# A change to a kernel

A Trainium2 kernel in raw Bass. Each change is traced through the code before it is run; then its result is given, and at the end why.

## The inputs

From the reference program:

~~~python
kernel_name = 'mk_prb_d1_jaxref_r8_9ae71d'
_drawn_inputs = setup_inputs
def setup_inputs(seed: int=0):
    np.random.seed(seed)
    _w = jnp.asarray
    def _L0_attn_setup():
        import jax, jax.numpy as jnp
        import numpy as np
        IN_DIM = 128
        OUT_DIM = 128
        key = jax.random.key(seed)
        ks = jax.random.split(key, 7)
        B, S = (4, 256)
        x = jax.random.normal(ks[0], (B, S, IN_DIM), dtype=jnp.float32)
        s = 1.0 / np.sqrt(IN_DIM)
        Wk = jax.random.uniform(ks[1], (OUT_DIM, IN_DIM), minval=-s, maxval=s, dtype=jnp.float32)
        Wq = jax.random.uniform(ks[2], (OUT_DIM, IN_DIM), minval=-s, maxval=s, dtype=jnp.float32)
        Wv = jax.random.uniform(ks[3], (OUT_DIM, IN_DIM), minval=-s, maxval=s, dtype=jnp.float32)
        bk = jax.random.uniform(ks[4], (OUT_DIM,), minval=-s, maxval=s, dtype=jnp.float32)
        bq = jax.random.uniform(ks[5], (OUT_DIM,), minval=-s, maxval=s, dtype=jnp.float32)
        bv = jax.random.uniform(ks[6], (OUT_DIM,), minval=-s, maxval=s, dtype=jnp.float32)
        return {'x': x, 'Wk': Wk, 'bk': bk, 'Wq': Wq, 'bq': bq, 'Wv': Wv, 'bv': bv}
    _L0_attn_in = _L0_attn_setup()
    def _L0_ffn_setup():
        import jax, jax.numpy as jnp
        import numpy as np
        D_MODEL = 128
        D_HIDDEN = 512
        NUM_BANKS = 16
        NUM_SELECTED = 2
        key = jax.random.key(seed)
        ks = jax.random.split(key, 7)
        s = 0.02
        return {'tensor': jax.random.normal(ks[0], (4, 128, D_MODEL), dtype=jnp.float32), 'Wr': jax.random.normal(ks[1], (D_MODEL, NUM_BANKS), dtype=jnp.float32) * s, 'br': jnp.zeros((NUM_BANKS,), dtype=jnp.float32), 'W1': jax.random.normal(ks[2], (NUM_BANKS, D_MODEL, D_HIDDEN), dtype=jnp.float32) * s, 'b1': jnp.zeros((NUM_BANKS, D_HIDDEN), dtype=jnp.float32), 'W2': jax.random.normal(ks[3], (NUM_BANKS, D_HIDDEN, D_MODEL), dtype=jnp.float32) * s, 'b2': jnp.zeros((NUM_BANKS, D_MODEL), dtype=jnp.float32)}
    _L0_ffn_in = _L0_ffn_setup()
    _d = {'L0_attn_x': _L0_attn_in['x'], 'L0_attn_Wk': _L0_attn_in['Wk'], 'L0_attn_bk': _L0_attn_in['bk'], 'L0_attn_Wq': _L0_attn_in['Wq'], 'L0_attn_bq': _L0_attn_in['bq'], 'L0_attn_Wv': _L0_attn_in['Wv'], 'L0_attn_bv': _L0_attn_in['bv'], 'L0_ffn_Wr': _L0_ffn_in['Wr'], 'L0_ffn_br': _L0_ffn_in['br'], 'L0_ffn_W1': _L0_ffn_in['W1'], 'L0_ffn_b1': _L0_ffn_in['b1'], 'L0_ffn_W2': _L0_ffn_in['W2'], 'L0_ffn_b2': _L0_ffn_in['b2']}
    _x0 = _d['L0_attn_x']
    _d['L0_attn_x'] = jax.random.normal(jax.random.fold_in(jax.random.key(seed), 1), (2, 1024, 128), dtype=_x0.dtype)
    del _x0
    return _d
def setup_inputs(seed=0):
    import zlib
    import numpy as np
    out = dict(_drawn_inputs(seed))
    spreads = {'L0_ffn_br': (0.0, 0.617), 'L0_ffn_b1': (0.0, 0.8), 'L0_ffn_b2': (0.0, 0.621)}
    factors = {'L0_attn_bk': 64.0,
     'L0_attn_bq': 30.672,
     'L0_ffn_Wr': 3.811,
     'L0_ffn_W1': 7.095,
     'L0_ffn_W2': 5.466,
     'L0_attn_Wq': 3.09}
    for name, (base, spread) in spreads.items():
        noise = np.random.default_rng([zlib.crc32(name.encode()), seed]).standard_normal(out[name].shape)
        drawn = base * np.exp(spread * noise) if base else spread * noise
        out[name] = jnp.asarray(drawn.astype(out[name].dtype))
    for name, factor in factors.items():
        out[name] = (out[name] * factor).astype(out[name].dtype)
    return out
~~~

## The kernel

This version passes the check below.

~~~python
from contextlib import ExitStack
import concourse.bass as bass
from concourse import mybir
ALU = mybir.AluOpType
ACT = mybir.ActivationFunctionType
AX = mybir.AxisListType
F32 = mybir.dt.float32
F16 = mybir.dt.float16
BF16 = mybir.dt.bfloat16
I32 = mybir.dt.int32
U32 = mybir.dt.uint32
P = 128
HUGE = 3.0e38
def attention_and_top2_experts(nc, x, Wk, bk, Wq, bq, Wv, bv, Wr, br, W1, b1, W2, b2, out):
    B, S, D = x.shape
    E = Wr.shape[1]
    HID = W1.shape[2]
    K = 2
    NT = B * S // P
    TB = S // P
    NCH = HID // P
    TILES = K * NT + E - 1
    EPS = 1e-5
    SCALE = float(D) ** -0.5
    G = 4
    NG = NT // G
    TOP = 8
    assert D == P and HID == NCH * P and E <= P
    ROW = D + 2
    TILE_COLS = TILES + 1
    LOST = 1 << 20
    WG = 4
    NW = E // WG
    NHB, NYB, NXS, NPB = 3, 6, 3, 4
    XG = [0, 4, 12, 24, TILES]
    IDS = 12
    NYL = 8
    TYL = NT // NYL
    WARM_UP = 14
    LATE = 3
    NBL = 4
    slots_dram = nc.dram_tensor("slots_dram", (P * TILES, ROW), I32).ap()
    pairs_dram = nc.dram_tensor("pairs_dram", (NT * P * K, D), F32).ap()
    with ExitStack() as ctx:
        def sb(name, shape, dt):
            return ctx.enter_context(nc.sbuf_tensor(name, shape, dt))
        def sem(name):
            return ctx.enter_context(nc.semaphore(name))
        xin = sb("xin", [P, NT, D], F32)
        rows = sb("rows", [P, NT, ROW], F32)
        xT = sb("xT", [P, NT * P], F32)
        qT = sb("qT", [P, NT * P], F32)
        kT = sb("kT", [P, NT * P], F32)
        v = sb("v", [P, NT, D], F32)
        w1 = sb("w1", [P, E, HID], F32)
        w1hi = sb("w1hi", [P, E, HID], F16)
        w2 = sb("w2", [P, E, HID], F32)
        probs = sb("probs", [P, 2, S], F32)
        probsT = [sb(f"probsT{n}", [P, 2, G * P], F32) for n in range(2)]
        b2t = sb("b2t", [P, E, D], F32)
        ybuf = sb("ybuf", [P, NYB, D], F32)
        wr = sb("wr", [P, E], F32)
        brb = sb("brb", [P, E], F32)
        bqk = sb("bqk", [P, 2], F32)
        bvb = sb("bvb", [P, D], F32)
        b1rows = sb("b1rows", [P, HID], F32)
        b1raw = sb("b1raw", [P, NCH, TILES + 1], F32)
        b1t = sb("b1t", [P, NCH, TILES + 1], F32)
        onehot = sb("onehot", [P, TILES + 1], F32)
        mv = sb("mv", [P, NT, 2], F32)
        std = sb("std", [P, NT], F32)
        rstd = sb("rstd", [P, NT], F32)
        nbias = sb("nbias", [P, NT], F32)
        epsc = sb("epsc", [P, 1], F32)
        ident = sb("ident", [P, P], F32)
        causal = sb("causal", [P, S], BF16)
        ones = sb("ones", [P, P], F32)
        tileno = sb("tileno", [P, 1], F32)
        tileno_i = sb("tileno_i", [P, 1], I32)
        expert_no = sb("expert_no", [P, E], F32)
        expert_no_i = sb("expert_no_i", [P, E], I32)
        top = sb("top", [P, NT, TOP], F32)
        slotrow = sb("slotrow", [P, K, NT], I32)
        tiles_of = sb("tiles_of", [P, 2, E], F32)
        cum = sb("cum", [P, E], F32)
        start = sb("start", [P, E], F32)
        base = sb("base", [P, E], F32)
        past = sb("past", [P, E], F32)
        expertf = sb("expertf", [P, 1], F32)
        own = sb("own", [P, E], F32)
        ownt = sb("ownt", [P, E], F32)
        spread = sb("spread", [P, TILE_COLS], F32)
        erow = sb("erow", [P, TILE_COLS], I32)
        second = sb("second", [P, TILE_COLS], I32)
        pair = sb("pair", [P, TILE_COLS], I32)
        factor_of = sb("factor_of", [P, 1], F32)
        cf = sb("cf", [P, TILE_COLS], F32)
        sumsq = sb("sumsq", [P, E], F32)
        floored = sb("floored", [P, E], F32)
        expo = sb("expo", [P, E], I32)
        expo2 = sb("expo2", [P, E], I32)
        pw = sb("pw", [P, E], I32)
        wscale = sb("wscale", [P, E], F32)
        gate = sb("gate", [P, K, NT], F32)
        gap = sb("gap", [P, NT], F32)
        exsum = sb("exsum", [P, NT], F32)
        negm = sb("negm", [P, NT], F32)
        rsum = sb("rsum", [P, NT], F32)
        rinv = sb("rinv", [P, NT], F32)
        slots = sb("slots", [P, TILES, ROW], F32)
        slots_i = slots[:, :, :].rearrange("p t c -> p (t c)").bitcast(I32).rearrange("p (t c) -> p t c", t=TILES)
        flat_slots = slots[:, :, :].rearrange("p t c -> p (t c)")
        pairs = flat_slots[:, 0:NT * K * D].rearrange("p (t k d) -> p t k d", k=K, d=D)
        rows_i = rows[:, :, :].rearrange("p t c -> p (t c)").bitcast(I32).rearrange("p (t c) -> p t c", t=NT)
        taken = [0]
        def early(n):
            a = taken[0]
            taken[0] += n
            assert taken[0] <= TILES * ROW
            return flat_slots[:, a:a + n]
        def early_f16(n):
            return early(n // 2).bitcast(F16)
        blank = early(NBL * ROW).rearrange("p (n c) -> p n c", c=ROW)
        stats = early(NT * 6).rearrange("p (t c) -> p t c", t=NT)
        before = early_f16(P)
        ones16 = early_f16(P)
        wqkv = early(3 * D).rearrange("p (n d) -> p n d", n=3)
        wqkvT = early(3 * D).rearrange("p (n d) -> p n d", n=3)
        lg = early(NT * E).rearrange("p (t e) -> p t e", e=E)
        pick = early(NT * TOP).bitcast(U32).rearrange("p (t n) -> p t n", n=TOP)
        pickf = early(NT * K).rearrange("p (t k) -> p t k", k=K)
        oh = early(K * NT * E).rearrange("p (k t e) -> p k t e", k=K, e=E)
        at = early(K * NT * E).rearrange("p (k t e) -> p k t e", k=K, e=E)
        pos = early(NT * E).rearrange("p (t e) -> p t e", e=E)
        keep = early_f16(E * NT).rearrange("p (e t) -> p e t", e=E)
        chosen = early_f16(E * NT).rearrange("p (e t) -> p e t", e=E)
        sofar = early_f16(E * NT).rearrange("p (e t) -> p e t", e=E)
        ex = early(NT * E).rearrange("p (t e) -> p t e", e=E)
        hid_w, xslot_w = NHB * HID, NXS * D
        assert hid_w + xslot_w <= NT * P
        hid = xT[:, 0:hid_w].rearrange("p (s h) -> p s h", s=NHB)
        xslot = xT[:, hid_w:hid_w + xslot_w].bitcast(F16).rearrange("p (s a d) -> p s a d", s=NXS, a=2)
        w1lo = w1[:, :, :].rearrange("p e h -> p (e h)").bitcast(F16).rearrange("p (e h) -> p e h", e=2 * E)
        pS = [ctx.enter_context(nc.psum_tensor(f"pS{n}", [P, 1024], F32)) for n in range(2)]
        pT = [ctx.enter_context(nc.psum_tensor(f"pT{n}", [P, 512], F32)) for n in range(2)]
        pO = [ctx.enter_context(nc.psum_tensor(f"pO{n}", [P, 512], F32)) for n in range(2)]
        def pA(n):
            return pS[n % 4 // 2][:, 512 * (n % 2):512 * (n % 2) + 512]
        x_in = [sem(f"x_in{g}") for g in range(NG)]
        router_in = sem("router_in")
        proj_in = sem("proj_in")
        bias_in = sem("bias_in")
        b1_in = sem("b1_in")
        b2_in = sem("b2_in")
        w1_in = [sem(f"w1_in{n}") for n in range(NW)]
        w2_in = [sem(f"w2_in{n}") for n in range(NW)]
        blank_sent = sem("blank_sent")
        rows_sent = sem("rows_sent")
        slots_in = [sem(f"slots_in{n}") for n in range(len(XG) - 1)]
        y_sent = [sem(f"y_sent{n}") for n in range(NYB)]
        pairs_in = [sem(f"pairs_in{n}") for n in range(NYL)]
        out_sent = sem("out_sent")
        ident_made = sem("ident_made")
        blank_made = sem("blank_made")
        consts = sem("consts")
        pool_step = sem("pool_step")
        dve_step = sem("dve_step")
        wT_done = sem("wT_done")
        wT_copied = sem("wT_copied")
        var_done = sem("var_done")
        std_done = sem("std_done")
        nbias_done = sem("nbias_done")
        xn_done = sem("xn_done")
        xT_done = sem("xT_done")
        xT_copied = sem("xT_copied")
        logits_done = sem("logits_done")
        lg_done = sem("lg_done")
        sofar_done = sem("sofar_done")
        ranks_done = sem("ranks_done")
        slotrow_done = sem("slotrow_done")
        spread_done = sem("spread_done")
        erow_made = sem("erow_made")
        erow_done = sem("erow_done")
        gap_done = sem("gap_done")
        ex_done = sem("ex_done")
        gates_done = sem("gates_done")
        proj_done = sem("proj_done")
        qk_copied = sem("qk_copied")
        v_copied = sem("v_copied")
        sq_done = sem("sq_done")
        onehot_done = sem("onehot_done")
        b1_made = sem("b1_made")
        b1_read = sem("b1_read")
        sums_done = sem("sums_done")
        scale_done = sem("scale_done")
        whi_done = sem("whi_done")
        wlo_done = sem("wlo_done")
        factor_done = sem("factor_done")
        cf_made = sem("cf_made")
        cf_done = sem("cf_done")
        s_done = sem("s_done")
        max_done = sem("max_done")
        exp_done = sem("exp_done")
        pt_done = sem("pt_done")
        pt_act = sem("pt_act")
        pt_dve = sem("pt_dve")
        rinv_done = sem("rinv_done")
        o_done = sem("o_done")
        o_read = sem("o_read")
        pair_done = sem("pair_done")
        xs_done = sem("xs_done")
        xs_lo = sem("xs_lo")
        l1_done = sem("l1_done")
        relu_done = sem("relu_done")
        l2_done = sem("l2_done")
        y_done = sem("y_done")
        res_done = sem("res_done")
        x_v = x.rearrange("b (t p) d -> p (b t) d", p=P)
        out_v = out.rearrange("b (t p) d -> p (b t) d", p=P)
        slots_v = slots_dram.rearrange("(t p) c -> p t c", p=P)
        blank_v = slots_dram.rearrange("(p t) c -> p t c", p=P)
        pairs_v = pairs_dram.rearrange("(t p k) d -> p t k d", p=P, k=K)
        w1_v = W1.rearrange("e d h -> d e h")
        w2_v = W2.rearrange("e (p c) m -> p e (c m)", p=P)
        block = ctx.enter_context(nc.Block())
        def groups_until(t):
            return sum(-(-(u % TB + 1) // G) for u in range(t))
        def chunk_of(j):
            return [n for n, a in enumerate(XG) if a <= j][-1]
        SQUARES = {0: (7,), 1: (8,), 2: (9,), 3: (10,), 4: (11,), 5: (12,), 6: (13,), 7: (14,), 8: (15,)}
        SCALES = {1: (0,), 3: (1,), 6: (2,), 10: (3,)}
        HIGH = {2: (0,), 3: (1,), 4: (2,), 5: (3,), 6: (4, 5), 7: (6, 7), 10: (8,), 11: (9,), 12: (10,)}
        HIGH_LATE = {0: (11,), 2: (12,), 4: (13,), 6: (14,), 8: (15,)}
        LOW = {3: (0,), 4: (1,), 5: (2,), 6: (3,), 7: (4, 5), 8: (6,), 9: (7,), 11: (8,), 12: (9,)}
        LOW_LATE = {0: (10,), 1: (11,), 3: (12,), 5: (13,), 7: (14,), 9: (15,)}
        @block.sync
        def _(sp):
            def load_x(g):
                sp.dma_start(xin[:, G * g:G * g + G, :], x_v[:, G * g:G * g + G, :]).then_inc(x_in[g], 16)
            load_x(0)
            load_x(1)
            sp.dma_start(wr[:, :], Wr).then_inc(router_in, 16)
            load_x(2)
            sp.dma_start(brb[:, :], br.rearrange("(a e) -> a e", a=1).broadcast_to([P, E])).then_inc(router_in, 16)
            load_x(3)
            for n, w in enumerate((Wq, Wk, Wv)):
                sp.dma_start(wqkv[:, n, :], w).then_inc(proj_in, 16)
            sp.dma_start(bqk[:, 0:1], bq.rearrange("(p a) -> p a", a=1)).then_inc(proj_in, 16)
            sp.dma_start(bqk[:, 1:2], bk.rearrange("(p a) -> p a", a=1)).then_inc(proj_in, 16)
            sp.dma_start(b1rows[0:E, :], b1).then_inc(b1_in, 16)
            sp.wait_ge(blank_made, 1)
            whole = TILES // NBL * NBL
            blank_i = blank.bitcast(I32)
            sp.dma_start(blank_v[:, 0:whole, :].rearrange("p (m n) c -> p m (n c)", n=NBL),
                         blank_i.rearrange("p n c -> p (n c)")[:, None, :].broadcast_to([P, TILES // NBL, NBL * ROW])
                         ).then_inc(blank_sent, 16)
            sp.dma_start(blank_v[:, whole:TILES, :], blank_i[:, 0:TILES - whole, :]).then_inc(blank_sent, 16)
            sp.dma_start(bvb[:, :], bv.rearrange("(a d) -> a d", a=1).broadcast_to([P, D])).then_inc(bias_in, 16)
            for n in range(NW):
                here = slice(WG * n, WG * n + WG)
                sp.dma_start(w1[:, here, :], w1_v[:, here, :]).then_inc(w1_in[n], 16)
            sp.dma_start(b2t[:, :, :], b2.rearrange("(a e) d -> a e d", a=1).broadcast_to([P, E, D])).then_inc(b2_in, 16)
            for n in range(NW):
                here = slice(WG * n, WG * n + WG)
                sp.dma_start(w2[:, here, :], w2_v[:, here, :]).then_inc(w2_in[n], 16)
            sp.wait_ge(proj_done, 3 * NG)
            sp.wait_ge(gates_done, 1)
            sp.wait_ge(rows_sent, 16 * K * NT)
            for n, (a, z) in enumerate(zip(XG, XG[1:])):
                sp.dma_start(slots_i[:, a:z, :], slots_v[:, a:z, :]).then_inc(slots_in[n], 16)
            for n in range(NYB):
                sp.wait_ge(y_sent[n], 16 * len(range(n, TILES, NYB)))
            for n in range(NYL):
                sp.dma_start(pairs[:, TYL * n:TYL * n + TYL, :, :],
                             pairs_v[:, TYL * n:TYL * n + TYL, :, :]).then_inc(pairs_in[n], 16)
            for n in range(NYL):
                sp.wait_ge(res_done, n + 1)
                sp.dma_start(out_v[:, TYL * n:TYL * n + TYL, :], xin[:, TYL * n:TYL * n + TYL, :]).then_inc(out_sent, 16)
            sp.wait_ge(out_sent, 16 * NYL)
        @block.gpsimd
        def _(pool):
            made = [0]
            def step(ins):
                made[0] += 1
                ins.then_inc(pool_step, 1)
                pool.wait_ge(pool_step, made[0])
            pool.memset(epsc[:, :], EPS)
            pool.memset(blank, 0.0)
            step(pool.memset(ident[:, :], 0.0))
            pool.affine_select(out=ident[:, :], in_=ident[:, :], compare_op=ALU.not_equal, fill=1.0,
                               base=0, pattern=[[-1, P]], channel_multiplier=1).then_inc(ident_made, 1)
            pool.iota(blank.bitcast(I32)[:, :, D:D + 1], pattern=[[0, NBL], [0, 1]], base=LOST,
                      channel_multiplier=0).then_inc(blank_made, 1)
            pool.iota(rows_i[:, :, D:D + 1], pattern=[[K * P, NT], [0, 1]], base=0, channel_multiplier=K)
            step(pool.iota(expert_no_i[:, :], pattern=[[1, E]], base=0, channel_multiplier=0))
            pool.tensor_copy(expert_no[:, :], expert_no_i[:, :])
            pool.memset(ones[:, :], 1.0)
            pool.memset(keep[:, :, 1:NT], 1.0)
            pool.memset(keep[:, :, 0:1], 0.0)
            pool.memset(ones16[:, :], 1.0 / P)
            step(pool.memset(before[:, :], 1.0))
            pool.affine_select(out=before[:, :], in_=before[:, :], compare_op=ALU.is_gt, fill=0.0,
                               base=0, pattern=[[1, P]], channel_multiplier=-1)
            step(pool.iota(tileno_i[:, :], pattern=[[0, 1]], base=0, channel_multiplier=1))
            pool.tensor_copy(tileno[:, :], tileno_i[:, :]).then_inc(consts, 1)
            step(pool.memset(causal[:, :], 0.0))
            pool.affine_select(out=causal[:, S - P:], in_=causal[:, S - P:], compare_op=ALU.is_ge, fill=-HUGE,
                               base=0, pattern=[[-1, P]], channel_multiplier=1).then_inc(consts, 1)
            pool.wait_ge(blank_sent, 32)
            pool.wait_ge(xn_done, NG)
            pool.wait_ge(slotrow_done, 1)
            for k in range(K):
                if k == 1:
                    pool.wait_ge(slotrow_done, 2)
                for t in range(NT):
                    pool.indirect_dma_start(slots_dram, bass.IndirectOffsetOnAxis(ap=slotrow[:, k, t:t + 1], axis=0),
                                            rows_i[:, t, :], None).then_inc(rows_sent, 16)
            for j in range(TILES):
                if j in XG:
                    pool.wait_ge(pair_done, XG.index(j) + 1)
                pool.wait_ge(y_done, j + 1)
                pool.indirect_dma_start(pairs_dram, bass.IndirectOffsetOnAxis(ap=pair[:, j:j + 1], axis=0),
                                        ybuf[:, j % NYB, :], None, bounds_check=NT * P * K - 1,
                                        oob_is_err=False).then_inc(y_sent[j % NYB], 16)
        @block.scalar
        def _(act):
            act.wait_ge(ident_made, 1)
            def std_of(g):
                act.wait_ge(var_done, g + 1)
                nc.scalar.activation(std[:, G * g:G * g + G], mv[:, G * g:G * g + G, 1], ACT.Sqrt,
                                     bias=epsc[:, :]).then_inc(std_done, 1)
            def normalise(g):
                act.wait_ge(nbias_done, g + 1)
                for t in range(G * g, G * g + G):
                    ins = nc.scalar.activation(rows[:, t, 0:D], xin[:, t, :], ACT.Identity, bias=nbias[:, t:t + 1],
                                               scale=rstd[:, t:t + 1])
                ins.then_inc(xn_done, 1)
            def xT_copy(g):
                act.wait_ge(xT_done, g + 1)
                nc.scalar.copy(xT[:, G * P * g:G * P * (g + 1)], pT[g % 2][:, :]).then_inc(xT_copied, 1)
            for g in range(NG):
                std_of(g)
                normalise(g)
                if g:
                    xT_copy(g - 1)
            xT_copy(NG - 1)
            act.wait_ge(wT_done, 1)
            nc.scalar.copy(wqkvT[:, :, :],
                           pS[1][:, 0:3 * D].rearrange("p (n d) -> p n d", n=3)).then_inc(wT_copied, 1)
            def squares(e):
                act.wait_ge(w1_in[e // WG], 16)
                nc.scalar.activation(w1hi[:, e, :], w1[:, e, :], ACT.Square,
                                     accum_out=sumsq[:, e:e + 1]).then_inc(sq_done, 1)
            act.wait_ge(proj_in, 16 * 5)
            for n in range(2 * NG):
                g, which = n // 2, n % 2
                act.wait_ge(proj_done, n + 1)
                nc.scalar.activation((qT, kT)[which][:, G * P * g:G * P * (g + 1)], pA(n), ACT.Identity,
                                     bias=bqk[:, which:which + 1]).then_inc(qk_copied, 1)
                if n >= 4:
                    squares(n - 4)
            for e in range(4, 7):
                squares(e)
            act.wait_ge(gap_done, 1)
            nc.scalar.activation(ex[:, :, :], ex[:, :, :], ACT.Exp)
            nc.scalar.activation(gap[:, :], gap[:, :], ACT.Exp).then_inc(ex_done, 1)
            def high(e):
                act.wait_ge(scale_done, e // WG + 1)
                nc.scalar.activation(w1hi[:, e, :], w1[:, e, :], ACT.Copy,
                                     scale=wscale[:, e:e + 1]).then_inc(whi_done, 1)
            def softmax(t):
                n = (t % TB + 1) * P
                act.wait_ge(max_done, t + 1)
                if t >= 2:
                    act.wait_ge(pt_done, groups_until(t - 1))
                nc.scalar.activation(probs[:, t % 2, 0:n], pS[t % 2][:, 0:n], ACT.Exp, bias=negm[:, t:t + 1],
                                     scale=-1.0, accum_out=rsum[:, t:t + 1]).then_inc(exp_done, 1)
            def probsT_copy(t):
                u = groups_until(t)
                n = min(t % TB + 1, G) * P
                act.wait_ge(pt_done, u + 1)
                if t >= 2:
                    act.wait_ge(o_done, t - 1)
                nc.scalar.copy(probsT[t % 2][:, 0, 0:n], pT[0][:, 0:n]).then_inc(pt_act, 1)
            def attention(a, z):
                softmax(a)
                softmax(a + 1)
                probsT_copy(a)
                for t in range(a, z):
                    if t + 1 < z:
                        probsT_copy(t + 1)
                    if t + 2 < z:
                        softmax(t + 2)
                    for e in SQUARES.get(t, ()):
                        squares(e)
                    for e in HIGH.get(t, ()):
                        high(e)
            attention(0, NT - LATE)
            act.wait_ge(cf_done, 1)
            for j in range(TILES):
                act.wait_ge(l1_done, j + 1)
                if j >= NHB:
                    act.wait_ge(l2_done, j - NHB + 1)
                for c in range(NCH):
                    here = slice(c * P, (c + 1) * P)
                    ins = nc.scalar.activation(hid[:, j % NHB, here], pA(j)[:, here], ACT.Relu, bias=b1t[:, c, j:j + 1])
                ins.then_inc(relu_done, 1)
                for e in HIGH_LATE.get(j, ()):
                    high(e)
            attention(NT - LATE, NT)
        @block.vector
        def _(dve):
            made = [0]
            def step(ins):
                made[0] += 1
                ins.then_inc(dve_step, 1)
                dve.wait_ge(dve_step, made[0])
            def moments(g):
                dve.wait_ge(x_in[g], 16)
                for t in range(G * g, G * g + G):
                    ins = dve.bn_stats(stats[:, t, :], xin[:, t, :])
                step(ins)
                for t in range(G * g, G * g + G):
                    ins = dve.bn_aggr(mv[:, t, :], stats[:, t, :])
                ins.then_inc(var_done, 1)
            def inverse_std(g):
                here = slice(G * g, G * g + G)
                dve.wait_ge(std_done, g + 1)
                step(dve.reciprocal(rstd[:, here], std[:, here]))
                dve.scalar_tensor_tensor(out=nbias[:, here], in0=mv[:, here, 0], scalar=-1.0, in1=rstd[:, here],
                                         op0=ALU.mult, op1=ALU.mult).then_inc(nbias_done, 1)
            def choose(half):
                n = NT // 2
                here = slice(n * half, n * half + n)
                tiles = range(n * half, n * half + n)
                dve.wait_ge(logits_done, NG // 2 * (half + 1))
                step(dve.tensor_tensor(lg[:, here, :], pO[half][:, 0:n * E].rearrange("p (t e) -> p t e", e=E),
                                       brb[:, None, :].broadcast_to([P, n, E]), ALU.add))
                for t in tiles:
                    ins = dve.max(top[:, t, :], lg[:, t, :])
                step(ins)
                for t in tiles:
                    ins = dve.max_index(pick[:, t, :], top[:, t, :], lg[:, t, :])
                step(ins)
                step(dve.tensor_copy(pickf[:, here, :], pick[:, here, 0:K]))
                dve.tensor_copy(rows_i[:, here, D + 1], pickf[:, here, 0])
                for k in range(K):
                    ins = dve.tensor_tensor(oh[:, k, here, :], expert_no[:, None, :].broadcast_to([P, n, E]),
                                            pickf[:, here, k:k + 1].broadcast_to([P, n, E]), ALU.is_equal)
                step(ins)
                return dve.tensor_tensor(chosen[:, :, here].rearrange("p e t -> p t e"), oh[:, 0, here, :],
                                         oh[:, 1, here, :], ALU.add)
            moments(0)
            moments(1)
            inverse_std(0)
            moments(2)
            inverse_std(1)
            moments(3)
            inverse_std(2)
            inverse_std(3)
            dve.wait_ge(router_in, 32)
            dve.wait_ge(consts, 1)
            choose(0)
            step(choose(1))
            def flat(a):
                return a.rearrange("p e t -> p (e t)")
            dve.tensor_tensor_scan(flat(sofar[:, :, :]), flat(keep[:, :, :]), flat(chosen[:, :, :]), 0.0, ALU.mult,
                                   ALU.add).then_inc(sofar_done, 1)
            dve.tensor_tensor(ex[:, :, :], lg[:, :, :], top[:, :, 0:1].broadcast_to([P, NT, E]), ALU.subtract)
            dve.tensor_tensor(gap[:, :], top[:, :, 1], top[:, :, 0], ALU.subtract).then_inc(gap_done, 1)
            dve.wait_ge(ranks_done, 1)
            earlier = pO[0][:, 0:E]
            total = pO[0][:, E:2 * E]
            step(dve.tensor_scalar(tiles_of[:, 0, :], total, 0.5 - 1.0 / (2 * P), 0.75, ALU.add, ALU.max))
            step(dve.tensor_scalar(tiles_of[:, 1, :], tiles_of[:, 0, :], float(1 << 23), float(1 << 23), ALU.add,
                                   ALU.subtract))
            step(dve.tensor_tensor_scan(cum[:, :], ones[:, 0:E], tiles_of[:, 1, :], 0.0, ALU.mult, ALU.add))
            step(dve.tensor_tensor(start[:, :], cum[:, :], tiles_of[:, 1, :], ALU.subtract))
            step(dve.scalar_tensor_tensor(out=base[:, :], in0=start[:, :], scalar=float(P), in1=earlier, op0=ALU.mult,
                                          op1=ALU.add))
            step(dve.scalar_tensor_tensor(out=pos[:, :, :], in0=sofar[:, :, :].rearrange("p e t -> p t e"), scalar=-1.0,
                                          in1=base[:, None, :].broadcast_to([P, NT, E]), op0=ALU.add, op1=ALU.add))
            for k in range(K):
                step(dve.tensor_tensor(at[:, k, :, :], oh[:, k, :, :], pos[:, :, :], ALU.mult))
                with nc.allow_low_precision(reason="whole numbers"):
                    dve.tensor_reduce(slotrow[:, k, :], at[:, k, :, :], AX.X, ALU.add).then_inc(slotrow_done, 1)
            def experts_of_tiles():
                step(dve.tensor_scalar(past[:, :], cum[:, :], tileno[:, :], None, ALU.is_le))
                step(dve.tensor_reduce(expertf[:, :], past[:, :], AX.X, ALU.add))
                step(dve.tensor_scalar(expertf[:, :], expertf[:, :], float(E - 1), None, ALU.min))
                dve.tensor_scalar(own[:, :], expert_no[:, :], expertf[:, :], None, ALU.is_equal)
                dve.tensor_scalar(spread[:, :], ident[:, 0:TILE_COLS], expertf[:, :], None,
                                  ALU.mult).then_inc(spread_done, 1)
            def rows_of_tiles():
                dve.wait_ge(erow_made, 1)
                dve.tensor_copy(erow[:, :], pO[1][:, 0:TILE_COLS]).then_inc(erow_done, 1)
                dve.tensor_scalar(onehot[:, :], pO[1][:, 0:TILE_COLS], tileno[:, :], None,
                                  ALU.is_equal).then_inc(onehot_done, 1)
            dve.wait_ge(consts, 2)
            experts_of_tiles()
            dve.wait_ge(bias_in, 16)
            for g in range(NG):
                dve.wait_ge(proj_done, 2 * NG + g + 1)
                dve.tensor_tensor(v[:, G * g:G * g + G, :], pA(g).rearrange("p (t d) -> p t d", t=G),
                                  bvb[:, None, :].broadcast_to([P, G, D]), ALU.add).then_inc(v_copied, 1)
                if g == 0:
                    rows_of_tiles()
            dve.wait_ge(b1_made, 1)
            dve.tensor_copy(b1raw[:, :, :], pO[0][:, 0:NCH * TILE_COLS].rearrange("p (c j) -> p c j", c=NCH)
                            ).then_inc(b1_read, 1)
            dve.wait_ge(ex_done, 1)
            step(dve.tensor_reduce(exsum[:, :], ex[:, :, :], AX.X, ALU.add))
            step(dve.reciprocal(gate[:, 0, :], exsum[:, :]))
            dve.tensor_tensor(gate[:, 1, :], gate[:, 0, :], gap[:, :], ALU.mult).then_inc(gates_done, 1)
            def scales(g, bank):
                s = slice(WG * g, WG * g + WG)
                dve.wait_ge(sums_done, g + 1)
                step(dve.tensor_scalar(floored[:, s], bank[:, s], 2.0 ** -100, None, ALU.max))
                step(dve.tensor_scalar(expo[:, s], floored[:, s].bitcast(I32), 1, None, ALU.logical_shift_right))
                step(dve.tensor_scalar(expo2[:, s], expo[:, s], float(127 << 22), None, ALU.add))
                step(dve.tensor_scalar(pw[:, s], expo2[:, s], 0xFF << 23, None, ALU.bitwise_and))
                dve.tensor_scalar(wscale[:, s].bitcast(I32), pw[:, s], -1.0, float((254 + 13) << 23), ALU.mult,
                                  ALU.add).then_inc(scale_done, 1)
            def low(e):
                dve.wait_ge(whi_done, e + 1)
                dve.wait_ge(scale_done, e // WG + 1)
                dve.scalar_tensor_tensor(out=w1lo[:, 2 * e, :], in0=w1[:, e, :], scalar=wscale[:, e:e + 1],
                                         in1=w1hi[:, e, :], op0=ALU.mult, op1=ALU.subtract).then_inc(wlo_done, 1)
            def row_max(t):
                n = (t % TB + 1) * P
                dve.wait_ge(s_done, t + 1)
                dve.tensor_tensor_reduce(out=pS[t % 2][:, 0:n], in0=pS[t % 2][:, 0:n], in1=causal[:, S - n:],
                                         scale=-SCALE, scalar=HUGE, op0=ALU.add, op1=ALU.min,
                                         accum_out=negm[:, t:t + 1]).then_inc(max_done, 1)
            def probsT_copy(t):
                if t % TB + 1 > G:
                    n = (t % TB + 1 - G) * P
                    dve.wait_ge(pt_done, groups_until(t) + 2)
                    if t >= 2:
                        dve.wait_ge(o_done, t - 1)
                    dve.tensor_copy(probsT[t % 2][:, 1, 0:n], pT[1][:, 0:n]).then_inc(pt_dve, 1)
            def inverse_sum(t):
                dve.wait_ge(exp_done, t + 1)
                dve.reciprocal(rinv[:, t:t + 1], rsum[:, t:t + 1]).then_inc(rinv_done, 1)
            def attended(t):
                dve.wait_ge(rinv_done, t + 1)
                dve.wait_ge(o_done, t + 1)
                dve.scalar_tensor_tensor(out=xin[:, t, :], in0=pO[t % 2][:, 0:D], scalar=rinv[:, t:t + 1],
                                         in1=xin[:, t, :], op0=ALU.mult, op1=ALU.add).then_inc(o_read, 1)
            def attention(a, z):
                row_max(a)
                row_max(a + 1)
                probsT_copy(a)
                for t in range(a, z):
                    if t + 2 < z:
                        row_max(t + 2)
                    inverse_sum(t)
                    if t + 1 < z:
                        probsT_copy(t + 1)
                    if t > a:
                        attended(t - 1)
                    for g in SCALES.get(t + 1, ()):
                        scales(g, pO[(t + 1) % 2])
                    for e in LOW.get(t, ()):
                        low(e)
                attended(z - 1)
            attention(0, NT - LATE)
            dve.wait_ge(scale_done, NW)
            step(dve.tensor_tensor(ownt[:, :], own[:, :], wscale[:, :], ALU.mult))
            step(dve.tensor_reduce(factor_of[:, :], ownt[:, :], AX.X, ALU.add))
            dve.tensor_scalar(spread[:, :], ident[:, 0:TILE_COLS], factor_of[:, :], None,
                              ALU.mult).then_inc(factor_done, 1)
            dve.wait_ge(cf_made, 1)
            dve.tensor_tensor(b1t[:, :, :], b1raw[:, :, :],
                              pO[1][:, None, 0:TILE_COLS].broadcast_to([P, NCH, TILE_COLS]), ALU.mult)
            dve.tensor_scalar(cf[:, :].bitcast(I32), pO[1][:, 0:TILE_COLS].bitcast(I32), -1.0, float(254 << 23),
                              ALU.mult, ALU.add).then_inc(cf_done, 1)
            ids = {}
            def load_ids(j):
                if j % IDS == 0:
                    z = min(j + IDS, TILES)
                    _, got = nc.values_load_multi_w_load_instructions(
                        erow[0:1, j:z], engines=[mybir.EngineType.DVE], min_val=0, max_val=E - 1,
                        skip_runtime_bounds_check_because="the numbers of experts are clamped")
                    ids.update(zip(range(j, z), got))
            def pairs_of(n):
                here = slice(XG[n], XG[n + 1])
                dve.wait_ge(slots_in[n], 16)
                step(dve.tensor_tensor(second[:, here], slots_i[:, here, D + 1], erow[:, here], ALU.not_equal))
                dve.tensor_tensor(pair[:, here], slots_i[:, here, D], second[:, here],
                                  ALU.bitwise_or).then_inc(pair_done, 1)
            def slot_parts(j):
                dve.wait_ge(xs_done, j + 1)
                if j >= NXS:
                    dve.wait_ge(l1_done, j - NXS + 1)
                step(dve.tensor_copy(xslot[:, j % NXS, 0, :], pT[j % 2][:, 0:D]))
                dve.tensor_tensor(xslot[:, j % NXS, 1, :], pT[j % 2][:, 0:D], xslot[:, j % NXS, 0, :],
                                  ALU.subtract).then_inc(xs_lo, 1)
            def y_of(j):
                load_ids(j)
                dve.wait_ge(l2_done, j + 1)
                if j >= NYB:
                    dve.wait_ge(y_sent[j % NYB], 16 * (j // NYB))
                dve.scalar_tensor_tensor(out=ybuf[:, j % NYB, :], in0=pO[j % 2][:, 0:D], scalar=cf[:, j:j + 1],
                                         in1=b2t[:, bass.ds(ids[j], 1), :].rearrange("p a d -> p (a d)"),
                                         op0=ALU.mult, op1=ALU.add).then_inc(y_done, 1)
            dve.wait_ge(b2_in, 16)
            dve.wait_ge(erow_done, 1)
            dve.wait_ge(cf_done, 1)
            slot_parts(0)
            slot_parts(1)
            pairs_of(0)
            for j in range(TILES):
                if j + 2 < TILES:
                    slot_parts(j + 2)
                if j >= 2:
                    y_of(j - 2)
                if j + 1 in XG[1:-1]:
                    pairs_of(XG.index(j + 1))
                for e in LOW_LATE.get(j, ()):
                    low(e)
            y_of(TILES - 2)
            y_of(TILES - 1)
            def combine(n):
                dve.wait_ge(pairs_in[n], 16)
                for k in range(K):
                    for t in range(TYL * n, TYL * n + TYL):
                        ins = dve.scalar_tensor_tensor(out=xin[:, t, :], in0=pairs[:, t, k, :],
                                                       scalar=gate[:, k, t:t + 1], in1=xin[:, t, :], op0=ALU.mult,
                                                       op1=ALU.add)
                    if k + 1 < K:
                        step(ins)
                ins.then_inc(res_done, 1)
            attention(NT - LATE, NT)
            dve.wait_ge(o_read, NT)
            for n in range(NYL):
                combine(n)
        @block.tensor
        def _(pe):
            pe.wait_ge(ident_made, 1)
            def keep_busy(n):
                for _ in range(n):
                    pe.matmul(pA(0)[:, 0:P], ident[:, :], ident[:, :], start=True, stop=True)
            def x_transposes(g):
                pe.wait_ge(xn_done, g + 1)
                if g >= 2:
                    pe.wait_ge(xT_copied, g - 1)
                for i in range(G):
                    ins = pe.transpose(pT[g % 2][:, i * P:(i + 1) * P], rows[:, G * g + i, 0:D], ident[:, :])
                ins.then_inc(xT_done, 1)
            def router(g):
                pe.wait_ge(xT_copied, g + 1)
                for i in range(G):
                    t = G * g + i
                    at = t % (NT // 2) * E
                    ins = pe.matmul(pO[g // (NG // 2)][:, at:at + E], xT[:, t * P:(t + 1) * P], wr[:, :],
                                    start=True, stop=True)
                ins.then_inc(logits_done, 1)
            def project_qk(n):
                g, which = n // 2, n % 2
                if n >= 4:
                    pe.wait_ge(qk_copied, n - 3)
                pe.matmul(pA(n), wqkvT[:, which, :], xT[:, G * P * g:G * P * (g + 1)], start=True,
                          stop=True).then_inc(proj_done, 1)
            def project_v(g):
                pe.wait_ge(qk_copied, 2 * NG - 3 + g)
                for i in range(G):
                    t = G * g + i
                    ins = pe.matmul(pA(g)[:, i * D:(i + 1) * D], xT[:, t * P:(t + 1) * P], wqkvT[:, 2, :],
                                    start=True, stop=True)
                ins.then_inc(proj_done, 1)
            keep_busy(WARM_UP)
            for g in range(NG):
                x_transposes(g)
                if g == 0:
                    keep_busy(8)
                if g == 1:
                    pe.wait_ge(router_in, 32)
                if g:
                    router(g - 1)
            pe.wait_ge(proj_in, 16 * 5)
            for n in range(3):
                ins = pe.transpose(pS[1][:, n * D:(n + 1) * D], wqkv[:, n, :], ident[:, :])
            ins.then_inc(wT_done, 1)
            router(NG - 1)
            pe.wait_ge(wT_copied, 1)
            for n in range(4):
                project_qk(n)
            pe.wait_ge(consts, 1)
            pe.wait_ge(sofar_done, 1)
            count = sofar[:, :, NT - 1]
            pe.matmul(pO[0][:, 0:E], before[:, :], count, start=True, stop=True)
            pe.matmul(pO[0][:, E:2 * E], ones16[:, :], count, start=True, stop=True).then_inc(ranks_done, 1)
            for n in range(4, 2 * NG):
                project_qk(n)
            for g in range(NG):
                project_v(g)
                if g == 0:
                    pe.wait_ge(consts, 2)
                    pe.wait_ge(spread_done, 1)
                    pe.matmul(pO[1][:, 0:TILE_COLS], ones[:, :], spread[:, :], start=True, stop=True).then_inc(erow_made, 1)
                if g == 2:
                    pe.wait_ge(b1_in, 16)
                    pe.wait_ge(slotrow_done, 2)
                    pe.wait_ge(onehot_done, 1)
                    for c in range(NCH):
                        ins = pe.matmul(pO[0][:, c * TILE_COLS:(c + 1) * TILE_COLS], b1rows[0:E, c:HID:NCH],
                                        onehot[0:E, :], start=True, stop=True)
                    ins.then_inc(b1_made, 1)
            def weight_sums(g, bank):
                pe.wait_ge(sq_done, WG * g + WG)
                s = slice(WG * g, WG * g + WG)
                pe.matmul(bank[:, s], ones[:, :], sumsq[:, s], start=True, stop=True).then_inc(sums_done, 1)
            def scores(t):
                n = (t % TB + 1) * P
                if t >= 2:
                    pe.wait_ge(exp_done, t - 1)
                if t == NT - LATE:
                    pe.wait_ge(relu_done, TILES)
                if t < 2:
                    pe.wait_ge(v_copied, NG)
                at = t // TB * S
                for a in range(0, n, 512):
                    z = min(a + 512, n)
                    ins = pe.matmul(pS[t % 2][:, a:z], qT[:, t * P:(t + 1) * P], kT[:, at + a:at + z],
                                    start=True, stop=True)
                ins.then_inc(s_done, 1)
            def probs_transposes(t):
                pe.wait_ge(exp_done, t + 1)
                if t >= 1:
                    pe.wait_ge(pt_act, t)
                    second = sum(u % TB + 1 > G for u in range(t))
                    if second:
                        pe.wait_ge(pt_dve, second)
                if t == NT - LATE:
                    pe.wait_ge(xs_lo, TILES)
                for a in range(0, t % TB + 1, G):
                    for j in range(a, min(a + G, t % TB + 1)):
                        ins = pe.transpose(pT[a // G][:, (j - a) * P:(j - a + 1) * P],
                                           probs[:, t % 2, j * P:(j + 1) * P], ident[:, :])
                    ins.then_inc(pt_done, 1)
            def attend(t):
                i = t % TB
                pe.wait_ge(pt_act, t + 1)
                if i + 1 > G:
                    pe.wait_ge(pt_dve, sum(u % TB + 1 > G for u in range(t + 1)))
                if t >= 2:
                    pe.wait_ge(o_read, t - 1)
                if t >= NT - LATE:
                    pe.wait_ge(y_done, TILES)
                if t == 1:
                    pe.wait_ge(onehot_done, 1)
                if t == 0:
                    pe.wait_ge(b1_read, 1)
                for g in SCALES.get(t, ()):
                    pe.wait_ge(scale_done, g + 1)
                for j in range(i + 1):
                    ins = pe.matmul(pO[t % 2][:, 0:D], probsT[t % 2][:, j // G, j % G * P:(j % G + 1) * P],
                                    v[:, t // TB * TB + j, :], start=(j == 0), stop=(j == i))
                ins.then_inc(o_done, 1)
            def attend_after(a, z):
                probs_transposes(a)
                if a + 2 < z:
                    scores(a + 2)
                for t in range(a, z):
                    if t + 1 < z:
                        probs_transposes(t + 1)
                    if t + 3 < z:
                        scores(t + 3)
                    for g in SCALES.get(t + 1, ()):
                        if t:
                            pe.wait_ge(o_read, t)
                        weight_sums(g, pO[(t + 1) % 2])
                    attend(t)
            scores(0)
            scores(1)
            attend_after(0, NT - LATE)
            pe.wait_ge(o_read, NT - LATE)
            pe.wait_ge(factor_done, 1)
            pe.matmul(pO[1][:, 0:TILE_COLS], ones[:, :], spread[:, :], start=True, stop=True).then_inc(cf_made, 1)
            ids = {}
            def load_ids(j):
                if j % IDS == 0:
                    z = min(j + IDS, TILES)
                    _, got = nc.values_load_multi_w_load_instructions(
                        erow[0:1, j:z], engines=[mybir.EngineType.PE], min_val=0, max_val=E - 1,
                        skip_runtime_bounds_check_because="the numbers of experts are clamped")
                    ids.update(zip(range(j, z), got))
            def slot_transpose(j):
                if j in XG:
                    pe.wait_ge(slots_in[XG.index(j)], 16)
                if j < 2:
                    pe.wait_ge(pt_act, NT - LATE)
                    pe.wait_ge(pt_dve, sum(u % TB + 1 > G for u in range(NT - LATE)))
                else:
                    pe.wait_ge(xs_lo, j - 1)
                pe.transpose(pT[j % 2][:, 0:D], slots[:, j, 0:D], ident[:, :]).then_inc(xs_done, 1)
            def hidden(j, c):
                x_hi, x_lo = xslot[:, j % NXS, 0, :], xslot[:, j % NXS, 1, :]
                to = pA(j)[:, c * P:(c + 1) * P]
                w_hi = w1hi[:, bass.ds(ids[j], 1), c:HID:NCH].rearrange("p a h -> p (a h)")
                w_lo = w1lo_of[:, bass.ds(ids[j], 1), c:HID:NCH].rearrange("p a h -> p (a h)")
                pe.matmul(to, w_hi, x_hi, start=True, stop=False)
                pe.matmul(to, w_hi, x_lo, start=False, stop=False)
                return pe.matmul(to, w_lo, x_hi, start=False, stop=True)
            def hidden_waits(j):
                load_ids(j)
                pe.wait_ge(xs_lo, j + 1)
                pe.wait_ge(wlo_done, min(j, E - 1) + 1)
                if j >= NPB:
                    pe.wait_ge(relu_done, j - NPB + 1)
            def result(r, c):
                w = w2[:, bass.ds(ids[r], 1), c * P:(c + 1) * P].rearrange("p a h -> p (a h)")
                return pe.matmul(pO[r % 2][:, 0:D], hid[:, r % NHB, c * P:(c + 1) * P], w, start=(c == 0),
                                 stop=(c == NCH - 1))
            def result_waits(r):
                pe.wait_ge(relu_done, r + 1)
                if r >= 2:
                    pe.wait_ge(y_done, r - 1)
                if r == 1:
                    pe.wait_ge(cf_done, 1)
            w1lo_of = w1[:, :, :].rearrange("p e h -> p (e h)").bitcast(F16).rearrange("p (e h) -> p e h", e=E)
            slot_transpose(0)
            slot_transpose(1)
            for n in range(NW):
                pe.wait_ge(w2_in[n], 16)
            for j in range(TILES):
                hidden_waits(j)
                for c in range(NCH):
                    ins = hidden(j, c)
                    if c == NCH - 1:
                        ins.then_inc(l1_done, 1)
                    if j >= 2:
                        if c == 0:
                            result_waits(j - 2)
                        ins = result(j - 2, c)
                        if c == NCH - 1:
                            ins.then_inc(l2_done, 1)
                if j + 2 < TILES:
                    slot_transpose(j + 2)
            for r in (TILES - 2, TILES - 1):
                result_waits(r)
                for c in range(NCH):
                    ins = result(r, c)
                ins.then_inc(l2_done, 1)
            scores(NT - LATE)
            scores(NT - LATE + 1)
            attend_after(NT - LATE, NT)
_INS = ["L0_attn_x", "L0_attn_Wk", "L0_attn_bk", "L0_attn_Wq", "L0_attn_bq", "L0_attn_Wv", "L0_attn_bv",
        "L0_ffn_Wr", "L0_ffn_br", "L0_ffn_W1", "L0_ffn_b1", "L0_ffn_W2", "L0_ffn_b2"]
def kernel(**inputs):
    import numpy as np
    import concourse.bacc as bacc
    from concourse import mybir as mb
    from concourse.bass_utils import run_bass_kernel_spmd
    nc = bacc.Bacc("TRN2", target_bir_lowering=False, num_devices=1)
    arrays, args = {}, []
    for name in _INS:
        a = np.ascontiguousarray(inputs[name])
        arrays[f"in_{name}"] = a
        args.append(nc.dram_tensor(f"in_{name}", a.shape, mb.dt.from_np(a.dtype), kind="ExternalInput").ap())
    out = nc.dram_tensor("out_0", inputs["L0_attn_x"].shape, F32, kind="ExternalOutput").ap()
    attention_and_top2_experts(nc, *args, out)
    r = run_bass_kernel_spmd(nc, [arrays], core_ids=[0])
    return r.results[0]["out_0"]
~~~

## The check

Each version is built for the chip and then run in the instruction-level simulator with its race detector on. The run must end, and the outputs must be finite and agree with the reference within bounds. A version can fail by a data race, a semaphore race, a deadlock, NaN or inf, wrong values, a read of memory that it has not written, or a refusal by the build. The simulator fills memory that was never written with NaN and refuses most reads of bytes that still belong to an earlier tile. The race detector takes semaphore waits and drains, with what follows from them, as order. Queue order serves between TensorE's matmuls and transposes, except in the row-tile case below; on another engine it does not order a compute instruction's write after an earlier compute instruction's read, whatever the distance. It also counts as data races, when nothing orders them, two engines on one PSUM bank and 32-partition quadrant, reads included; two matmuls from different row tiles of one tiling mode into one bank and quadrant; and two Pool instructions in which different Q7 cores both read or both write the same 16 partitions, the cores being counted from each operand's start partition. A wait on an engine's compute instruction covers its earlier compute instructions. Most reads of SBUF or PSUM bytes last written under another tensor's name are refused, padding included.

## Change 1, to the kernel above

~~~diff
--- before.py
+++ after.py
@@ -313,6 +313,8 @@
                 if k == 1:
                     pool.wait_ge(slotrow_done, 2)
                 for t in range(NT):
+                    if NT * k + t >= 2:
+                        pool.wait_ge(rows_sent, 16 * (NT * k + t - 1))
                     pool.indirect_dma_start(slots_dram, bass.IndirectOffsetOnAxis(ap=slotrow[:, k, t:t + 1], axis=0),
                                             rows_i[:, t, :], None).then_inc(rows_sent, 16)
             for j in range(TILES):
~~~

### Trace

1. The diff has one hunk, in the `@block.gpsimd` loop that scatters `rows_i` into `slots_dram`. Before the indirect DMA numbered n = `NT * k + t`, for n >= 2, it adds `pool.wait_ge(rows_sent, 16 * (NT * k + t - 1))`. It touches only semaphore `rows_sent`. No buffer, bank, shape, tag or operand changes.

2. Sizes: x is (2, 1024, 128), so NT = 2*1024/128 = 16 and K = 2. The loop issues 32 DMAs, n = 0..31. Each carries `.then_inc(rows_sent, 16)`, so the final value is 512.

3. Users of `rows_sent`: the only incrementers are these 32 DMAs. The existing waiter is on SP, `sp.wait_ge(rows_sent, 16 * K * NT)`, which needs 512, the whole total. Only one set of increments can make 512, namely all of them. No line clears the semaphore.

4. New wait values by hand. n = 0 and 1: none. n = 2: at least 16. n = 3: at least 32. n = 16 (k = 1, t = 0), after `pool.wait_ge(slotrow_done, 2)`: at least 240. n = 31: at least 480. Before DMA n issues, n DMAs have been issued, with at most 16n increments, and the wait asks for 16(n - 1).

5. Can it deadlock? At n = 2 the required 16 is available from DMAs 0 and 1, both already issued with their waits behind them. At n = 16 the required 240 comes from DMAs 0..15, which can reach 256. `slotrow_done` comes from VectorE, whose path to both reductions waits on `ranks_done` and not on `rows_sent`. The threshold is always below what was issued, so every wait ends.

6. Could Pool's delay close a cycle elsewhere? SP waits for 512 before loading `slots_in`, and Pool next waits on `pair_done` and `y_done`, which lie downstream of that load. All 32 DMAs still issue before those waits, so the order is unchanged in kind.

7. Which increments meet the wait at n = 2? DMA 0 and DMA 1 are issued back to back on the Pool queue with nothing between them, and both may be in flight. Each adds 16 to the same semaphore. The value 16 can come from all of DMA 0, from all of DMA 1, or from a mix of partial counts. The Trainium skill's DMA page says exactly this: when two DMAs in flight share one semaphore, a wait for the earlier one's count can pass on the later one's early engine completions, and it asks for one semaphore per in-flight slot.

8. Does queue order settle it? Both DMAs come from Pool through the software generator. The same page says that nothing orders DMAs across the 16 engines and that completion is not implied by sharing a queue. So parts of DMA 1 finishing before DMA 0 are not excluded, and no other wait stands between them.

9. Does the later chain repair it? At n = 3 the wait is for 32, with DMAs 0, 1 and 2 issued, 48 possible. The first wait never established that DMA 0 ended, so any two of the three can supply the count. At n = 31, 480 of a possible 496 is asked for, and any one DMA may be the missing one. Every one of the 30 new waits has this slack of one DMA.

10. Contrast with the other reused DMA semaphore, `y_sent[j % NYB]`. DMA j is issued only after `y_done`, and VectorE's `y_of(j)` first waits `y_sent[j % NYB]` for `16 * (j // NYB)`, all earlier increments on that semaphore. At most one is outstanding there, so each threshold has one possible source. The new wait lacks that property.

11. Is data harmed? The DMAs read `rows_i` and `slotrow`, written before `xn_done` and `slotrow_done`, and write distinct slots over blanks ordered by `blank_sent` at 32. SP's final 512 still covers every scatter before the `slots_v` load. Results would stay right, since the new wait guards no bytes; a data race or wrong values does not follow.

12. Build: the wait is an ordinary semaphore instruction on Pool with a Python constant of at most 480, below the 512 that SP already waits for. Nothing there suggests a refusal.

13. Weighing: no deadlock, no data fault. The remaining fault is the ambiguous threshold, present from the first new wait at n = 2, on every schedule. The check names a wait that different increments can meet as a failure in itself, so a semaphore race is forecast.

Verdict before the run: it fails with a semaphore race (chance of passing: 13 in 100).

### Result

The version failed with a semaphore race.

~~~text
SemaphoreRace: Pool (I-155) waits for semaphore $118 rows_sent >= 16, which can be met by Pool (I-149) (incremented it to 16) and also by Pool (I-152) (incremented it to 32): on hardware the wait may pass after either.
~~~

## Trying a fix

Step 7 found this fault: I-149 and I-152 are DMAs 0 and 1, and the Pool wait I-155, `rows_sent >= 16`, is the one before DMA 2. The repair must give each DMA that can be in flight its own semaphore, so two semaphores by parity.

~~~diff
--- before.py
+++ after.py
@@ -156,5 +156,5 @@
         w2_in = [sem(f"w2_in{n}") for n in range(NW)]
         blank_sent = sem("blank_sent")
-        rows_sent = sem("rows_sent")
+        rows_sent = [sem(f"rows_sent{n}") for n in range(2)]
         slots_in = [sem(f"slots_in{n}") for n in range(len(XG) - 1)]
         y_sent = [sem(f"y_sent{n}") for n in range(NYB)]
@@ -266,5 +266,6 @@
             sp.wait_ge(proj_done, 3 * NG)
             sp.wait_ge(gates_done, 1)
-            sp.wait_ge(rows_sent, 16 * K * NT)
+            for n in range(2):
+                sp.wait_ge(rows_sent[n], 16 * len(range(n, K * NT, 2)))
             for n, (a, z) in enumerate(zip(XG, XG[1:])):
                 sp.dma_start(slots_i[:, a:z, :], slots_v[:, a:z, :]).then_inc(slots_in[n], 16)
@@ -314,8 +315,9 @@
                     pool.wait_ge(slotrow_done, 2)
                 for t in range(NT):
-                    if NT * k + t >= 2:
-                        pool.wait_ge(rows_sent, 16 * (NT * k + t - 1))
+                    n = NT * k + t
+                    if n >= 2:
+                        pool.wait_ge(rows_sent[n % 2], 16 * (n // 2))
                     pool.indirect_dma_start(slots_dram, bass.IndirectOffsetOnAxis(ap=slotrow[:, k, t:t + 1], axis=0),
-                                            rows_i[:, t, :], None).then_inc(rows_sent, 16)
+                                            rows_i[:, t, :], None).then_inc(rows_sent[n % 2], 16)
             for j in range(TILES):
                 if j in XG:
~~~

Before DMA n, its semaphore has received exactly n // 2 issued increments of 16, and the wait asks for all of them. The next increment there is issued after the wait. Two DMAs may still overlap. SP waits for 256 on each semaphore, so all 32 scatters precede the load. One more semaphore is allocated, which should fit the 256 on the core, of which some are reserved. No threshold exceeds what was issued, so no deadlock is expected. Chance of passing: 95 in 100.

The patched version passed the check.

The run confirms that the two semaphores, taken by parity, pass the check; the patched version was not run on a chip. The patch cures the fault and enforces the bound of two scatters in flight that the change's waits only aimed at, at the price of one more semaphore. "The repair must give each DMA that can be in flight its own semaphore" is too strong: one semaphore with a wait for all `16 * (NT * k + t)` would also serve, but gives up that overlap.

## Why change 1 failed

The deciding rule: a wait can be met by different DMAs when an increment that it does not count is ordered neither after the wait nor after the increments that it counts. At the first new wait the increment of DMA 1 is such a one: DMA 1 is issued before the wait, and nothing orders it after DMA 0. Before the change, the one wait on it was SP's `16 * K * NT`, which needs every scatter.

On a chip the wait could pass early, but it guards no bytes: the scatters read finished `rows_i` and `slotrow`, and SP still waits for 512. By the code only the checker objects (not run on a chip).

The trace in hindsight. The forecast was right, and step 7 decided it; that step holds. Recounted: 32 scatters, final value 512; thresholds 16 at 2, 32 at 3, 240 at 16, 480 at 31; 30 new waits. All agree with the code.

Step 9 is loose where it says "any one DMA may be the missing one": at 31, 480 can also be reached by partial counts of several DMAs, so more than one may be unfinished, as step 7 itself allows for mixed counts.

Step 10 is wrong to call `y_sent[j % NYB]` "the other reused DMA semaphore". `blank_sent`, `router_in`, `proj_in` and `out_sent` also take several DMAs each, and each is waited for at its full total. Step 13 credits the check with saying what a semaphore race is; the check only lists it as a failure, and the message describes it.

The failing run bears out only the first wait, since its message names no later one. The patched version has a wait at the same 30 places, each for all that was issued on its semaphore, and passed.

To carry over. When a wait is added on a semaphore that several DMAs increment, look at each increment that its threshold does not count. It is safe if it is ordered after the wait, or after the increments that are counted; if it is ordered after neither, different DMAs can meet the wait. Where all the DMAs are issued by the waiting engine and may be in flight together, a threshold equal to everything issued so far is safe.
